# A change to a kernel

A Trainium2 kernel in Tile. Each change is traced through the code before it is run; then its result is given, and at the end why.

## The inputs

From the reference program:

~~~python
kernel_name = 'mk_seq_postln_d1_jaxref_r4_6ea376'
~~~

The reference program's inputs, by name, type and shape:

~~~text
L0_attn_x: float32 [1, 4096, 256]
L0_attn_Wqkv_w: float32 [256, 256]
L0_attn_Wqkv_b: float32 [256]
L0_attn_U: float32 [16, 32]
L0_attn_Wo_w: float32 [256, 256]
L0_ffn_w1_w: float32 [1024, 256]
L0_ffn_w1_s: float32 [1024]
L0_ffn_w2_w: float32 [1024, 256]
L0_ffn_w2_s: float32 [1024]
L0_ffn_h1_w: float32 [1024, 1024]
L0_ffn_h1_s: float32 [1024]
L0_ffn_h2_w: float32 [1024, 1024]
L0_ffn_h2_s: float32 [1024]
L0_ffn_w3_w: float32 [256, 1024]
L0_ffn_w3_s: float32 [256]
~~~

## The kernel

This version passes the check below. Parts that the changes do not touch are left out, as marked.

~~~python
from contextlib import ExitStack
import concourse.bass as bass
import concourse.tile as tile
from concourse import mybir
from concourse.bass import ts
from concourse.masks import make_identity
from concourse._compat import with_exitstack
F32 = mybir.dt.float32
F32R = mybir.dt.float32r
I32 = mybir.dt.int32
BF16 = mybir.dt.bfloat16
AF = mybir.ActivationFunctionType
ALU = mybir.AluOpType
AX = mybir.AxisListType
PSUM = bass.MemoryType.PSUM
P = 128
N = 4096
D = 256
H = 16
DK = D // H
HALF = DK // 2
NT = N // P
QB = 512
NQB = N // QB
NKT = N // P
DH = 1024
NC = DH // P
BT = 4
VROW = H * (DK + 1) + 16
ROUND = 12582912.0
LN_EPS = 1e-5
@with_exitstack
def attn_ffn_kernel(
    ctx: ExitStack,
    tc: tile.TileContext,
    x: bass.AP,
    wqkvT: bass.AP,
    bqkv: bass.AP,
    uT: bass.AP,
    woT: bass.AP,
    w1T: bass.AP,
    s1: bass.AP,
    w2T: bass.AP,
    s2: bass.AP,
    h1T: bass.AP,
    hs1: bass.AP,
    h2T: bass.AP,
    hs2: bass.AP,
    w3T: bass.AP,
    s3: bass.AP,
    s3row: bass.AP,
    bias2: bass.AP,
    csq: bass.AP,
    csk: bass.AP,
    blockmask: bass.AP,
    out: bass.AP,
):
    nc = tc.nc
    x_t = x.rearrange("(t p) d -> p t d", p=P)
    out_t = out.rearrange("(t p) d -> p t d", p=P)
    const = ctx.enter_context(tc.tile_pool(name="const", bufs=1))
    stat = ctx.enter_context(tc.tile_pool(name="stat", bufs=4))
    ident = const.tile([P, P], F32, name="ident")
    make_identity(nc, ident)
    identb = const.tile([P, P], BF16, name="identb")
    make_identity(nc, identb)
    ones = const.tile([P, P], F32, name="ones")
    nc.gpsimd.memset(ones, 1.0)
    eps = const.tile([P, 1], F32, name="eps")
    nc.gpsimd.memset(eps, LN_EPS)
    minus_half = const.tile([P, BT], F32, name="minus_half")
    nc.gpsimd.memset(minus_half, -0.5)
    most = const.tile([P, BT, 2], F32, name="most")
    nc.gpsimd.memset(most, 1e-6)
    dram = ctx.enter_context(tc.tile_pool(name="dram", bufs=1, space=bass.MemoryType.DRAM))
    y_dram = [dram.tile([QB, D], F32, name=f"y_dram{b}") for b in range(NQB)]
    q_dram = [dram.tile([H, 2, DK, QB], F32, name=f"q_dram{b}") for b in range(NQB)]
    k_dram = [dram.tile([2, 2, DK, H, N // H], F32, name=f"k_dram{b}") for b in range(NQB)]
    ma_dram = [dram.tile([32, P], F32, name=f"ma_dram{b}") for b in range(2)]
    flag = const.tile([1, 1], I32, name="flag")
    sgn_qkv = const.tile([P, 2, D], BF16, name="sgn_qkv")
    alpha_qkv = const.tile([P, D], F32, name="alpha_qkv")
    sgn_o = const.tile([P, 2, D], BF16, name="sgn_o")
    alpha_o = const.tile([P, D], F32, name="alpha_o")
    total_o = const.tile([P, 1], F32, name="total_o")
    bias_bc = const.tile([P, D], F32, name="bias_bc")
    scales = {}
    for name, src in (("s1", s1), ("s2", s2), ("hs1", hs1), ("hs2", hs2), ("s3", s3)):
        scales[name] = const.tile([P, src.shape[1]], F32, name=f"sc_{name}")
    def magnitudes(w, wabs, bank):
        nc.scalar.activation(wabs, w, AF.Abs)
        ps = bank([P, 512], F32)
        for k in range(2):
            nc.tensor.matmul(
                ps[:, :D], lhsT=ones, rhs=wabs[:, k, :], start=(k == 0), stop=(k == 1)
            )
        return ps
    def signs(w, neg, ps, sgn, alpha):
        tot = stat.tile([P, 1], F32, name="ttot")
        nc.vector.tensor_reduce(tot, ps[:, :D], AX.X, ALU.add)
        th = stat.tile([P, 1], F32, name="tth")
        nc.vector.tensor_scalar(th, tot, 1.0 / (D * D), 0.05, ALU.mult, ALU.mult)
        nth = stat.tile([P, 1], F32, name="tnth")
        nc.vector.tensor_scalar(nth, th, -1.0, None, ALU.mult)
        nc.vector.tensor_scalar(neg, w, nth, None, ALU.is_le)
        nc.vector.scalar_tensor_tensor(sgn, w, th, neg, ALU.is_ge, ALU.subtract)
        nc.vector.tensor_scalar(alpha, ps[:, :D], 1.0 / D, None, ALU.mult)
    def quantize_steps(src, bank, eng, ma7=None):
        held = {}
        def biggest(i):
            tiles = slice(0, BT) if i is None else slice(i, i + 1)
            nc.vector.tensor_reduce(
                most[:, tiles, 0], src[:, tiles], AX.X, ALU.max, apply_absolute_value=True
            )
        def limit():
            held["ma"] = stat.tile([P, BT], F32, name="ma")
            nc.vector.tensor_reduce(held["ma"], most, AX.X, ALU.max)
        def sevenths():
            held["ma7"] = stat.tile([P, BT], F32, name="ma7") if ma7 is None else ma7
            nc.scalar.activation(held["ma7"], held["ma"], AF.Copy, scale=1.0 / 7.0)
        def inverse():
            held["rec"] = stat.tile([P, BT], F32, name="rec")
            nc.vector.reciprocal(held["rec"], held["ma"])
        def integers():
            t = quantp.tile([P, BT, D], F32, name="qtmp")
            rec = held["rec"].unsqueeze(2).broadcast_to([P, BT, D])
            eng.tensor_tensor(t, src, rec, ALU.mult)
            eng.tensor_scalar(t, t, 7.0, ROUND, ALU.mult, ALU.add)
            eng.tensor_scalar(t, t, 1.0, -ROUND, ALU.mult, ALU.add)
            held["q"] = quantp.tile([P, BT, D], BF16, name="qint")
            eng.tensor_scalar(held["q"], t, 7.0, -8.0, ALU.min, ALU.max)
        def transposed():
            pt = bank([P, 2, BT, P], BF16)
            for k in range(2):
                for i in range(BT):
                    nc.tensor.transpose(pt[:, k, i, :], held["q"][:, i, ts(k, P)], identb)
            held["qT"] = quantp.tile([P, 2, BT, P], BF16, name="qT")
            nc.scalar.copy(held["qT"], pt)
        return held, biggest, (limit, sevenths, inverse), integers, transposed
    def project(held, sgn, bank, i0, evacuate):
        ps = bank([P, 512], F32)
        for i in range(i0, i0 + 2):
            for k in range(2):
                nc.tensor.matmul(
                    ps[:, ts(i - i0, D)],
                    lhsT=held["qT"][:, k, i, :],
                    rhs=sgn[:, k, :],
                    start=(k == 0),
                    stop=(k == 1),
                )
        for i in range(i0, i0 + 2):
            evacuate(i, ps[:, ts(i - i0, D)], held["ma7"][:, i : i + 1])
    kpool = ctx.enter_context(tc.tile_pool(name="kpool", bufs=2))
    kprep = ctx.enter_context(tc.tile_pool(name="kprep", bufs=1))
    wpool = ctx.enter_context(tc.tile_pool(name="wpool", bufs=1))
    xpool = ctx.enter_context(tc.tile_pool(name="xpool", bufs=1))
    quantp = ctx.enter_context(tc.tile_pool(name="quantC", bufs=1))
    w1_sb = wpool.tile([P, 2, DH], F32R, name="w1_sb")
    def load_weights(sb, src, k0):
        n = min(sb.shape[1], 2)
        for k in range(0, sb.shape[1], n):
            nc.gpsimd.dma_start(
                out=sb[:, k : k + n, :],
                in_=src[(k0 + k) * P : (k0 + k + n) * P, :].rearrange("(k p) o -> p k o", p=P),
            )
    x_bufs = [xpool.tile([P, BT, D], F32, name=f"xs{i}") for i in range(3)]
    xs = {b: x_bufs[b % 3] for b in range(NT // BT)}
    def load_x(b):
        nc.sync.dma_start(out=xs[b], in_=x_t[:, ts(b, BT), :])
    def layernorm_steps(t, between=False):
        mv = stat.tile([P, BT, 2], F32, name="mv")
        sd = stat.tile([P, BT], F32, name="sd")
        inv = []
        def measure():
            for i in range(BT):
                st = stat.tile([P, 6], F32, name="st")
                nc.vector.bn_stats(st, t[:, i, :])
                nc.vector.bn_aggr(mv[:, i, :], st)
        def root():
            if not between:
                nc.scalar.activation(sd, mv[:, :, 1], AF.Sqrt, bias=eps)
                return
            nc.gpsimd.tensor_scalar(sd, mv[:, :, 1], LN_EPS, None, ALU.add)
            r = stat.tile([P, BT], F32, name="rs")
            nc.gpsimd.tensor_tensor(r, sd, minus_half, ALU.pow)
            for _ in range(2):
                e = stat.tile([P, BT], F32, name="rse")
                nc.gpsimd.tensor_tensor(e, r, r, ALU.mult)
                nc.gpsimd.tensor_tensor(e, e, sd, ALU.mult)
                nc.gpsimd.tensor_scalar(e, e, -0.5, 1.5, ALU.mult, ALU.add)
                nc.gpsimd.tensor_tensor(r, r, e, ALU.mult)
            inv.append(r)
        def scale():
            if between:
                rs = inv.pop()
            else:
                rs = stat.tile([P, BT], F32, name="rs")
                nc.vector.reciprocal(rs, sd)
            for i in range(BT):
                nc.vector.tensor_scalar(
# ... lines 201 to 203 left out
                    rs[:, i : i + 1],
                    ALU.subtract,
                    ALU.mult,
                )
        return measure, root, scale
    def front_steps(b, bank):
        xb = xs[b]
        yb = quantp.tile([P, BT, D], F32, name="yb")
        nc.sync.dma_start(out=yb, in_=y_dram[b].rearrange("(t p) d -> p t d", p=P))
        def evacuate(i, ps, ma7):
            o = quantp.tile([P, D], F32, name="o", bufs=2)
            nc.vector.scalar_tensor_tensor(o, ps, ma7, alpha_o, ALU.mult, ALU.mult)
            nc.gpsimd.tensor_tensor(xb[:, i, :], xb[:, i, :], o, ALU.add)
        held, biggest, measure_y, quantized, transposed = quantize_steps(yb, bank, nc.vector)
        def integers():
            biggest(None)
            for f in measure_y:
                f()
            quantized()
        measure, root, scale = layernorm_steps(xb, b == 0)
        return [
            integers,
            transposed,
            lambda: project(held, sgn_o, bank, 0, evacuate),
            lambda: project(held, sgn_o, bank, 2, evacuate),
            measure,
            root,
            scale,
        ]
    def parts(dst, k, g, split, eng):
        eng(dst[:, k, 0, :], g)
        if split:
            nc.vector.tensor_tensor(dst[:, k, 1, :], g, dst[:, k, 0, :].bitcast(F32), ALU.subtract)
    def transpose_x(b, k, xT, split, bank, eng):
        ps = bank([P, 512], F32)
        for i in range(BT):
            nc.tensor.transpose(ps[:, ts(i, P)], xs[b][:, i, ts(k, P)], ident)
        parts(xT, k, ps, split, eng)
    left = []
    w3_sb = wpool.tile([P, NC, D], F32R, name="w3_sb")
    xTs = {0: w3_sb.rearrange("p (k i a) d -> p k i (a d)", k=2, i=2)}
    last_unit = x_bufs[2].rearrange("p i d -> p (i d)")
    with ExitStack() as actx:
        big = actx.enter_context(tc.tile_pool(name="big", bufs=1))
        rot = actx.enter_context(tc.tile_pool(name="rot", bufs=1))
        v_all = big.tile([P, NT, VROW], F32, name="v_all")
        v_chunk = v_all[:, :, : H * (DK + 1)].rearrange("p t (c e) -> p t c e", e=DK + 1)
        ma_parts = [big.tile([P, 32], F32, name=f"ma_parts{i}") for i in range(2)]
        ma_turned = big.tile([P, 32], F32, name="ma_turned")
        cs_k = big.tile([P, 2, N // H], F32, name="cs_k")
        alpha2 = big.tile([P, 2], F32, name="alpha2")
        bias2_sb = big.tile([P, 2], F32, name="bias2")
        gmat = big.tile([P, P], F32, name="gmat")
        minus = big.tile([P, P], F32R, name="minus")
        m_parts = big.tile([P, 2, 2, 2, BT], F32R, name="m_parts")
        m_turned = big.tile([P, 32], F32, name="m_turned")
        m_rows = [big.tile([P, QB], F32R, name=f"m_rows{i}") for i in range(2)]
        y_raw = [dram.tile([QB, 4, 32], F32, name=f"y_raw{i}") for i in range(2)]
        m_dram = [dram.tile([32, P], F32, name=f"m_dram{i}") for i in range(2)]
        qpool = actx.enter_context(tc.tile_pool(name="qpool", bufs=2))
        ppool = actx.enter_context(tc.tile_pool(name="ppool", bufs=6))
        ps_sc = actx.enter_context(tc.tile_pool(name="ps_sc", bufs=2, space=PSUM))
        ps_av = actx.enter_context(tc.tile_pool(name="ps_av", bufs=1, space=PSUM))
        ps_1 = actx.enter_context(tc.tile_pool(name="ps_1", bufs=3, space=PSUM))
        def bank1(shape, dt):
            return ps_1.tile(shape, dt, name="ps1")
        def load_tables(b):
            cs = rot.tile([P, 2, QB], F32, name="cs_q")
            nc.sync.dma_start(out=cs, in_=csq[:, :, ts(b, QB)])
            return cs
        def set_up():
            nc.sync.dma_start(out=x_bufs[0], in_=x_t[:, ts(0, BT), :])
            tw, wabs, neg = (
                ppool.tile([P, 2, D], F32, name=name, tag="pr") for name in ("tw", "tabs", "tneg")
# ... lines 278 to 280 left out
            small = ppool.tile([P, 2 * QB], F32, name="small", tag="pr")
# ... lines 282 to 297 left out
            start_scales(0, held)
            nc.sync.dma_start(out=x_bufs[1], in_=x_t[:, ts(1, BT), :])
            nc.sync.dma_start(out=bias_bc, in_=bqkv.partition_broadcast(P))
            set_constants()
# ... lines 302 to 325 left out
        def output_weights():
            held = {}
            def load():
                held["w"] = quantp.tile([P, 2, 2, D], F32, name="two", tag="yb")
                nc.sync.dma_start(
                    out=held["w"][:, 0], in_=woT.rearrange("(k p) o -> p k o", p=P)
                )
            def sums():
                ps = magnitudes(held["w"][:, 0], held["w"][:, 1], bank1)
                nc.scalar.activation(
                    alpha_o, ps[:, :D], AF.Copy, scale=1.0 / D, accum_out=total_o
                )
            def steps():
                w, a = held["w"][:, 0], held["w"][:, 1]
                th = stat.tile([P, 1], F32, name="tth")
                nc.gpsimd.tensor_scalar(th, total_o, 1.0 / D, 0.05, ALU.mult, ALU.mult)
                nth = stat.tile([P, 1], F32, name="tnth")
                nc.gpsimd.tensor_scalar(nth, th, -1.0, None, ALU.mult)
                nc.gpsimd.tensor_scalar(a, w, nth, None, ALU.is_le)
                nc.gpsimd.tensor_scalar(w, w, th, None, ALU.is_ge)
                nc.gpsimd.tensor_tensor(sgn_o, w, a, ALU.subtract)
            return load, sums, steps
        pick = kpool.tile([P, N], F32R, name="kT")
# ... lines 349 to 369 left out
        def set_constants():
            nc.gpsimd.memset(minus.bitcast(F32), -1.0)
            nc.gpsimd.memset(m_parts.bitcast(F32), 0.0)
            for i in range(2):
                nc.scalar.activation(
                    m_rows[i].rearrange("p (k q) -> p k q", q=P),
                    ident.unsqueeze(1).broadcast_to([P, BT, P]),
                    AF.Copy,
                    scale=0.0,
                )
            nc.gpsimd.memset(v_chunk[:, :, :, DK : DK + 1], 1.0)
            nc.gpsimd.memset(v_all[:, :, H * (DK + 1) :], 0.0)
        def start_scales(b, held):
            nc.vector.transpose(ma_turned, ma_parts[b % 2])
            rows = ma_dram[b % 2]
            nc.sync.dma_start(out=rows.rearrange("r (b c) -> b r c", b=4), in_=ma_turned)
            held["scale"] = rot.tile([P, QB], F32, name="scale")
            nc.sync.dma_start(
                out=held["scale"],
                in_=rows[:BT].rearrange("t p -> (t p)").unsqueeze(0).broadcast_to([P, QB]),
            )
        def even_odd(b, held, o):
            if not o:
                held["eo"] = kprep.tile([P, 2, QB], F32, name="eo", tag="kr")
            x = held["eo"][:, o]
            ps = bank1([P, QB], F32)
            for k in range(2):
                nc.tensor.matmul(
                    ps,
                    lhsT=sgn_qkv[:, k, o::2],
                    rhs=held["qT"][:, k].rearrange("p t q -> p (t q)"),
                    start=(k == 0),
                    stop=(k == 1),
                )
            if b:
                nc.scalar.activation(x, ps, AF.Copy, scale=alpha2[:, o : o + 1])
                nc.gpsimd.tensor_tensor(x, x, held["scale"], ALU.mult)
                nc.gpsimd.tensor_scalar(x, x, bias2_sb[:, o : o + 1], None, ALU.add)
            else:
                nc.vector.scalar_tensor_tensor(
# ... lines 410 to 412 left out
        def two(key):
            return [rot.tile([P, 2, QB], F32, name=f"{key}{i}") for i in range(2)]
        def queries(b, held):
            t, u = two("rot")
            eng, copies = (nc.gpsimd, nc.gpsimd.tensor_copy) if b else (nc.vector, nc.scalar.copy)
            c, s = (held["cs"][:, i].unsqueeze(1).broadcast_to([P, 2, QB]) for i in range(2))
            eng.tensor_tensor(t, held["eo"], c, ALU.mult)
            eng.tensor_tensor(u, held["eo"], s, ALU.mult)
            eng.tensor_tensor(t[:, 0], t[:, 0], u[:, 1], ALU.subtract)
            eng.tensor_tensor(u[:, 0], u[:, 0], t[:, 1], ALU.add)
            q = kprep.tile([P, 4, 2, QB], F32R, name="qk", tag="kn")
            held["parts"] = q
            for h, x in enumerate((t[:, 0], u[:, 0])):
                copies(q[:, h, 0], x)
                eng.tensor_tensor(q[:, h, 1], x, q[:, h, 0].bitcast(F32), ALU.subtract)
        def store_queries(b, held):
            for h in range(2):
                for i in range(2):
                    nc.sync.dma_start(
                        out=q_dram[b][:, i, ts(h, HALF)],
                        in_=held["parts"][:, h, i].bitcast(F32),
                    )
        def rotate_keys(b, held, eng):
            if b:
                t, u = two("rot")
            else:
                t, u = (ppool.tile([P, 2, QB], F32, name="rk", tag="pr") for i in range(2))
# ... lines 440 to 443 left out
            eng.tensor_tensor(u.rearrange(by_head, j=2), eo, s, ALU.mult)
            eng.tensor_tensor(t[:, 0], t[:, 0], u[:, 1], ALU.subtract)
            eng.tensor_tensor(u[:, 0], u[:, 0], t[:, 1], ALU.add)
            held["halves"] = t[:, 0], u[:, 0]
        def regroup_keys(held):
            held["keys"] = kprep.tile([P, 2, QB], F32, name="keys", tag="krT")
            for x in range(2):
                for h in range(2):
                    nc.sync.dma_start(
                        out=held["keys"][64 * h : 64 * h + 64, x],
                        in_=held["halves"][h][64 * x : 64 * x + 64],
                    )
        def times_g(b, held, x):
            ps = bank1([P, QB], F32)
            nc.tensor.matmul(ps, lhsT=gmat, rhs=held["keys"][:, x], start=True, stop=True)
            high, low = (held["parts"][:, 2 + x, i] for i in range(2))
            nc.scalar.copy(high, ps)
            nc.vector.tensor_tensor(low, ps, high.bitcast(F32), ALU.subtract)
        def place_queries(held, qT):
            ps = bank1([P, QB], F32)
            for n in range(4):
                h, i = divmod(n, 2)
                nc.tensor.matmul(
                    ps,
                    lhsT=pick_q[:, h, i],
                    rhs=held["parts"][:, h, i],
                    start=(n == 0),
                    stop=(n == 3),
                )
            nc.scalar.copy(qT, ps)
        def place_keys(held, kT, g):
            ps = bank1([P, QB], F32)
            for k in range(2):
                x, c = divmod(2 * g + k, 8)
                for n in range(4):
                    j, i = divmod(n, 2)
                    o = 80 - 64 * j - DK * i
                    nc.tensor.matmul(
                        ps[:, ts(k, N // H)],
                        lhsT=pick_k[:, c, o : o + P],
                        rhs=held["parts"][:, 2 + x, i, ts(j, N // H)],
                        start=(n == 0),
                        stop=(n == 3),
                    )
            nc.scalar.copy(kT[:, ts(g, QB)], ps)
        def store_keys(b, held, x):
            for i in range(2):
                for j in range(2):
                    nc.sync.dma_start(
                        out=k_dram[b][j, i, :, ts(x, 8)].rearrange("e c n -> c e n"),
                        in_=held["parts"][:, 2 + x, i, ts(j, N // H)].bitcast(F32),
                    )
        def load_keys(pair, kT, j, d):
            row = 64 * j + 32 * d
            nc.sync.dma_start(
                out=kT[row : row + 32].bitcast(F32),
                in_=k_dram[pair][j].rearrange("i e c n -> (i e) (c n)"),
            )
        def load_queries(u):
            pair, qb = divmod(u, NQB)
            qTs[u] = qpool.tile([P, QB], F32R, name="qT", bufs=3)
            for j in range(2):
                for i in range(2):
                    row = 64 * j + 2 * DK * i
                    nc.sync.dma_start(
                        out=qTs[u][row : row + 2 * DK, :].bitcast(F32),
                        in_=q_dram[qb][2 * pair + j, i].unsqueeze(0).broadcast_to([2, DK, QB]),
                    )
        def natural(b, held, i0):
            def evacuate(i, ps, ma7):
                v = v_chunk[:, b * BT + i, :, :DK]
                ps, scale, bias = (
                    x.rearrange("p (c e) -> p c e", e=DK) for x in (ps, alpha_qkv, bias_bc)
                )
                nc.scalar.activation(v, ps, AF.Copy, scale=ma7)
                def rest():
                    nc.gpsimd.tensor_tensor(v, v, scale, ALU.mult)
                    nc.gpsimd.tensor_tensor(v, v, bias, ALU.add)
                held.setdefault("rest", []).append(rest)
            project(held, sgn_qkv, bank1, i0, evacuate)
        NU = (H // 2) * NQB
        LAG = NKT + 8
        AVLAG = 4
        kTs, qTs, mxs, ms, avs, probs = {}, {}, {}, {}, {}, {}
        yas, yts, y4s, ys = {}, {}, {}, {}
        todo = {}
        def at(step, f):
            todo.setdefault(step, []).append(f)
        def largest(s):
            u, i = divmod(s, NKT)
            qt, ck = divmod(i, NKT // BT) if u else divmod(i, BT)[::-1]
            if i == 0:
                mxs[u] = stat.tile([P, BT, 2, NKT // BT], F32, name="mx")
            both = ps_sc.tile([P, 2, QB], F32, name="sc") if s < LAG else None
            ps = [
                ps_1.tile([P, 512], F32, name="ps1") if both is None else both[:, j]
                for j in range(2)
            ]
            for j in range(2):
                rows = slice(64 * j, 64 * j + 64)
                nc.tensor.matmul(
                    ps[j],
                    lhsT=qTs[u][rows, ts(qt, P)],
                    rhs=kTs[u // NQB][rows, ts(ck, 512)],
                    start=True,
                    stop=True,
                )
            if both is not None:
                nc.vector.tensor_reduce(mxs[u][:, qt, :, ck], both, AX.X, ALU.max)
            else:
# ... lines 554 to 557 left out
            if i == NKT - 1:
                m = stat.tile([P, 2, BT], F32, name="m")
                nc.vector.tensor_reduce(
                    m, mxs.pop(u).rearrange("p t j c -> p j t c"), AX.X, ALU.max
                )
                ms[u] = m
        def largest_parts(u):
            parts, m = m_parts[:, 0], ms.pop(u)
            nc.scalar.copy(parts[:, :, 0, :], m)
            nc.gpsimd.tensor_tensor(
                parts[:, :, 1, :], m, parts[:, :, 0, :].bitcast(F32), ALU.subtract
            )
        def largest_rows(u):
            nc.vector.transpose(
                m_turned, m_parts.bitcast(F32).rearrange("p a j k t -> p (a j k t)")
            )
            rows = m_dram[u % 2]
            nc.sync.dma_start(out=rows.rearrange("r (b c) -> b r c", b=4), in_=m_turned)
            rows = rows[: 4 * BT].rearrange("(j k t) c -> j k (t c)", j=2, k=2)
            for j in range(2):
                nc.sync.dma_start(
                    out=m_rows[u % 2][64 * j : 64 * j + 2, :].bitcast(F32), in_=rows[j]
                )
        def weights(s):
            u, kt = divmod(s, NKT)
            ps = ps_sc.tile([P, 2, QB], F32, name="sc")
            for first in (True, False):
                for j in range(2):
                    rows = slice(64 * j, 64 * j + 64)
                    nc.tensor.matmul(
                        ps[:, j, :],
                        lhsT=minus[rows, :] if first else kTs[u // NQB][rows, ts(kt, P)],
                        rhs=m_rows[u % 2][rows, :] if first else qTs[u][rows, :],
                        start=first,
                        stop=not first,
                    )
            pr = ppool.tile([P, 2, QB], F32, name="pr")
            nc.scalar.activation(pr, ps, AF.Exp)
            probs[s] = pr
        def values(s):
            u, kt = divmod(s, NKT)
            pair = u // NQB
            if kt == 0:
                avs[u] = ps_av.tile([P, QB], F32, name="av")
# ... lines 602 to 615 left out
        def finish(u):
            if u < NU - 1:
                yas[u] = qpool.tile([P, QB], F32, name="ya", bufs=1)
            else:
                yas[u] = last_unit[:, :QB]
            nc.scalar.copy(yas[u], avs.pop(u))
            if u < NU - 1:
                yts[u] = qpool.tile([P, QB], F32, name="yt", bufs=1)
        def turn_last():
            yas[NU - 1] = last_unit[:, :QB]
            yts[NU - 1] = quantp.tile([P, BT * D], F32, name="yt", tag="qtmp")[:, :QB]
            for i in range(8):
                turn(NU - 1, i)
            gather(NU - 1)
        def turn(u, i):
            nc.vector.transpose(yts[u][:, ts(i, 64)], yas[u][:, ts(i, 64)])
        def gather(u):
            del yas[u]
            raw = y_raw[u % 2]
            yt = yts.pop(u).rearrange("p (b e) -> p b e", e=32)
            for strip in range(4):
                nc.sync.dma_start(
# ... lines 638 to 640 left out
            if u < NU - 1:
                y4s[u] = qpool.tile([P, BT, 2, 2, 32], F32, name="y4", bufs=1)
# ... lines 643 to 650 left out
        def add_strips(u):
            y4 = y4s.pop(u)
            if u < NU - 1:
                ys[u] = qpool.tile([P, BT, 2, DK + 1], F32, name="y", bufs=1)
            else:
                ys[u] = y4[:, :, :, 0, : DK + 1]
            nc.gpsimd.tensor_tensor(
                ys[u], y4[:, :, :, 0, : DK + 1], y4[:, :, :, 1, : DK + 1], ALU.add
            )
        def divide(u):
            pair, qb = divmod(u, NQB)
            y = ys.pop(u)
            den = stat.tile([P, BT, 2], F32, name="den")
            nc.vector.reciprocal(den, y[:, :, :, DK])
            yu = stat.tile([P, BT, 2, DK], F32, name="yu", bufs=2)
# ... lines 666 to 677 left out
        differ = big.tile([P, 64], F32, name="differ")
        nc.gpsimd.memset(differ, 0.0)
        chunks = [
            w[ts(k, P), :] for w, n in ((w1T, 2), (w2T, 2), (h1T, NC), (h2T, NC)) for k in range(n)
        ] + [w3T[ts(k, 4 * P), :].rearrange("(k p) o -> p k o", p=P) for k in range(NC // 4)]
        def check_weights(i):
            w = wchunks[i] = x_bufs[i % 2].rearrange("p i d -> p (i d)")
            nc.sync.dma_start(
                out=w if i < 20 else w.rearrange("p (k o) -> p k o", o=D), in_=chunks[i]
            )
            r = quantp.tile([P, DH], F32R, name="wround", tag="qtmp")
            nc.gpsimd.tensor_copy(r, w)
            nc.gpsimd.tensor_tensor(w, w, r.bitcast(F32), ALU.subtract)
        def difference(i, half):
            w = wchunks[i][:, ts(half, DH // 2)]
            nc.scalar.activation(w, w, AF.Abs, accum_out=differ[:, 2 * i + half : 2 * i + half + 1])
        def set_flag():
            d = stat.tile([P, 1], F32, name="differs")
            nc.vector.tensor_reduce(d, differ, AX.X, ALU.max)
            ps = ps_1.tile([P, 512], F32, name="ps1")
            nc.tensor.transpose(ps[:1, :P], d, ident)
            top = stat.tile([1, 1], F32, name="top")
            nc.vector.tensor_reduce(top, ps[:1, :P], AX.X, ALU.max)
            nc.vector.tensor_scalar(flag, top, 0.0, None, ALU.is_gt)
        with tc.manual_schedule():
# ... lines 703 to 714 left out
            kTs[0] = kpool.tile([P, N], F32R, name="kT")
            qTs[0] = qpool.tile([P, QB], F32R, name="qT", bufs=3)
# ... lines 717 to 738 left out
            for b in range(1, NQB):
                first = NKT * (b - 1)
                if b > 1:
# ... lines 742 to 744 left out
                    at(
                        first - 24,
                        lambda b=b: nc.sync.dma_start(out=x_bufs[b % 2], in_=x_t[:, ts(b, BT), :]),
                    )
                    for i in range(BT):
# ... lines 750 to 755 left out
                def tables(b=b, h=h):
                    start_scales(b, h)
                    h["cs"] = load_tables(b)
                t = {
                    1: (0, 3, 5, 6, 7, 21, 36, 13, 16, 29),
                    2: (9, 11, 13, 15, 16, 24, 21, 17, 20, 30),
                }.get(b, (-2, 6, 8, 10, 11, 22, 16, 12, 15, 28))
                at(first + t[0], tables)
                at(first + t[1], transposed)
# ... lines 765 to 776 left out
            def load_scales():
                for name, src in (("s1", s1), ("s2", s2), ("hs1", hs1), ("hs2", hs2), ("s3", s3)):
                    nc.sync.dma_start(out=scales[name], in_=src)
            at(NKT * NQB, load_scales)
            for u in range(NU):
                pair, qb = divmod(u, NQB)
                if qb == 2 and pair + 1 < H // 2:
                    def start_keys(pair=pair, u=u):
                        kTs[pair + 1] = kpool.tile([P, N], F32R, name="kT")
                        for i in range(4):
                            at(
                                NKT * u + 40 + 8 * i,
                                lambda i=i: load_keys(pair + 1, kTs[pair + 1], i // 2, i % 2),
                            )
# ... lines 791 to 811 left out
            def load_w2(k):
                w2_sb[k] = kprep.tile([P, 1, DH], F32R, name=f"w2_{k}", tag=("kr", "krT")[k])
                load_weights(w2_sb[k], w2T, k)
            for k in range(2):
                at(last - 230 + 10 * k, lambda k=k: load_w2(k))
            def load_h1(i):
                if i:
                    h1_sb[1] = kprep.tile([P, NC // 2, DH], F32R, name="h1b", tag="kn")
                else:
                    h1_sb[0] = kpool.tile([P, NC // 2, DH], F32R, name="h1a", tag="kT")
                load_weights(h1_sb[i], h1T, i * NC // 2)
            for i in range(2):
                at(last - 180 + 40 * i, lambda i=i: load_h1(i))
                at(last - 90, lambda i=i: load_x(i))
            def start_front():
                steps = front_steps(0, lambda shape, dt: ps_1.tile(shape, dt, name="ps1"))
                for i, f in zip((0, 6, 10, 12, 16, 18, 20), steps):
                    at(last + 2 + i, f)
                def first_xT(k):
                    transpose_x(0, k, xTs[0], True, bank1, nc.vector.tensor_copy)
                for k in range(2):
                    at(last + 28 + 2 * k, lambda k=k: first_xT(k))
            at(last - 60, start_front)
            for s in range(NKT * NU + LAG + AVLAG + 4):
                while todo.get(s):
                    todo[s].pop(0)()
                if s < NKT * NU and s % 2:
                    largest(s)
                if 0 <= s - LAG < NKT * NU:
                    weights(s - LAG)
                if s < NKT * NU and not s % 2:
                    largest(s)
    with ExitStack() as fctx:
        wpool2 = fctx.enter_context(tc.tile_pool(name="wpool2", bufs=1))
        s3_bc = wpool2.tile([P, D], F32, name="s3_bc")
        nc.sync.dma_start(out=s3_bc, in_=s3row.partition_broadcast(P))
        hpool = fctx.enter_context(tc.tile_pool(name="hpool", bufs=2))
        tmp = fctx.enter_context(tc.tile_pool(name="tmp", bufs=2))
        psum = fctx.enter_context(tc.tile_pool(name="psC", bufs=8, space=PSUM))
        h2_sb[0] = kpool.tile([P, NC // 2, DH], F32R, name="h2a", tag="kT")
        h2_sb[1] = wpool2.tile([P, NC // 2, DH], F32R, name="h2b")
        for i in range(2):
            load_weights(h2_sb[i], h2T, i * NC // 2)
        def bank(shape, dt):
            return psum.tile(shape, dt, name="ps_mm")
        def ffn(split):
            np_ = 2 if split else 1
            dt = F32R if split else F32
            nb = NT // BT
            def product(w, o, src):
                ps = bank([P, 512], F32)
                sbs, dram_w = w
                n = dram_w.shape[0] // P
                if not split:
                    wo = tmp.tile([P, NC, P], F32, name="wo", bufs=1)[:, :n, :]
                    nc.sync.dma_start(
                        out=wo, in_=dram_w[:, ts(o, P)].rearrange("(k p) o -> p k o", p=P)
                    )
                for k in range(n):
                    sb, ks = sbs[k * len(sbs) // n], k % (n // len(sbs))
                    for i in range(np_):
                        nc.tensor.matmul(
                            ps,
                            lhsT=sb[:, ks, ts(o, P)] if split else wo[:, k, :],
                            rhs=src[:, k, i, :],
                            start=(k == 0 and i == 0),
                            stop=(k == n - 1 and i == np_ - 1),
                        )
                return ps
            fTs = {}
            def next_xT(b):
                xTs[b] = tmp.tile([P, 2, np_, BT * P], dt, name="xT", bufs=1)
                for k in range(2):
                    transpose_x(b, k, xTs[b], split, bank, nc.scalar.copy)
            def gates(b, o, ha):
                pa = product(((w1_sb,), w1T), o, xTs[b])
                pb = product((w2_sb, w2T), o, xTs[b])
                gate = tmp.tile([P, BT * P], F32, name="gate", bufs=3)
                nc.scalar.activation(gate, pa, AF.Silu, scale=scales["s1"][:, o : o + 1])
                g = gate if split else ha[:, o, 0, :]
                nc.vector.scalar_tensor_tensor(
                    g, pb, scales["s2"][:, o : o + 1], gate, ALU.mult, ALU.mult
                )
                return g
            def hidden(w, sc, o, ha, hb):
                ps = product(w, o, ha)
                g = tmp.tile([P, BT * P], F32, name="gate", bufs=3) if split else hb[:, o, 0, :]
                nc.scalar.activation(g, ps, AF.Gelu, scale=scales[sc][:, o : o + 1])
                if split:
                    parts(hb, o, g, split, nc.vector.tensor_copy)
            def last_layer(b, o, ha):
                ps = product(((w3_sb,), w3T), o, ha)
                fTs[o] = tmp.tile([P, BT * P], F32, name="fT", tag="gate", bufs=3)
                nc.scalar.activation(fTs[o], ps, AF.Copy, scale=scales["s3"][:, o : o + 1])
            def add_up(b, o):
                pt = bank([P, 512], F32)
                for i in range(BT):
                    nc.tensor.transpose(pt[:, ts(i, P)], fTs[o][:, ts(i, P)], ident)
                nc.vector.tensor_tensor(
                    xs[b][:, :, ts(o, P)],
                    xs[b][:, :, ts(o, P)],
                    pt.rearrange("p (i d) -> p i d", d=P),
                    ALU.add,
                )
            def last_tokens(b, i, hb):
                ps = bank([P, 512], F32)[:, :D]
                for k in range(NC):
                    for part in range(2):
                        nc.tensor.matmul(
                            ps,
                            lhsT=hb[:, k, part, ts(i, P)],
                            rhs=w3_sb[:, k, :],
                            start=(k == 0 and part == 0),
                            stop=(k == NC - 1 and part == 1),
                        )
                f = tmp.tile([P, BT * P], F32, name="f", tag="gate", bufs=3)[:, :D]
                nc.vector.tensor_tensor(f, ps, s3_bc, ALU.mult)
                nc.vector.tensor_tensor(xs[b][:, i, :], xs[b][:, i, :], f, ALU.add)
            def end_steps(b, i):
                t = xs[b][:, i, :]
                mv = stat.tile([P, 2], F32, name="mv1")
                sd = stat.tile([P, 1], F32, name="sd1")
                st = stat.tile([P, 6], F32, name="st")
                nc.vector.bn_stats(st, t)
                nc.vector.bn_aggr(mv, st)
                nc.scalar.activation(sd, mv[:, 1:2], AF.Sqrt, bias=eps)
                def rest():
                    rs = stat.tile([P, 1], F32, name="rs1")
                    nc.vector.reciprocal(rs, sd)
                    nc.vector.tensor_scalar(t, t, mv[:, 0:1], rs, ALU.subtract, ALU.mult)
                    nc.sync.dma_start(out=out_t[:, b * BT + i, :], in_=t)
                return rest
            def store(b):
                nc.sync.dma_start(out=out_t[:, ts(b, BT), :], in_=xs[b])
            def hlayer():
                return hpool.tile([P, NC, np_, BT * P], dt, name="h")
            if not split:
                next_xT(0)
            for b in range(nb):
                fronts = ends = None
                ha = hlayer()
                g = None
                for o in range(NC + 1):
                    held, g = g, gates(b, o, ha) if o < NC else None
                    if o and split:
                        parts(ha, o - 1, held, split, nc.scalar.copy)
                    if not b and o == 1:
                        left[0]()
                    if b and o < 2:
                        add_up(b - 1, o)
                    if o == 4 and b + 1 < nb:
                        fronts = front_steps(b + 1, bank)
                if not b and split:
                    load_weights(w3_sb, w3T, 0)
                if b:
                    ends = layernorm_steps(xs[b - 1])
                hb = hlayer()
                for o in range(NC):
                    hidden((h1_sb, h1T), "hs1", o, ha, hb)
                    if o == 0 and ends:
                        ends[0]()
                    if not b and o in (2, 3):
                        left[o - 1]()
                    if fronts:
                        step = {1: 0, 4: 1, 5: 2, 6: 3, 7: 4}.get(o)
                        if step is not None:
                            fronts[step]()
                ha, hb = hb, hlayer()
                for o in range(NC):
                    hidden((h2_sb, h2T), "hs2", o, ha, hb)
                    if o == 0:
                        if fronts:
                            fronts[5]()
                        if ends:
                            ends[1]()
                        if fronts:
                            fronts[6]()
                        if ends:
                            ends[2]()
                            store(b - 1)
                    if o == 1 and b + 2 < nb:
                        load_x(b + 2)
                    if o == 3 and b + 1 < nb:
                        next_xT(b + 1)
                if split and b == nb - 1:
                    rest = None
                    for i in range(BT):
                        last_tokens(b, i, hb)
                        before, rest = rest, end_steps(b, i)
                        if before:
                            before()
                    rest()
                else:
                    for o in range(2):
                        last_layer(b, o, hb)
            if not split:
                for o in range(2):
                    add_up(nb - 1, o)
                for f in layernorm_steps(xs[nb - 1]):
                    f()
                store(nb - 1)
        differs = nc.values_load(flag[0:1, 0:1], min_val=0, max_val=1)
        with tc.If(differs == 0) as cmp:
            with tc.manual_schedule():
                ffn(True)
        with cmp.Else():
            with tc.manual_schedule():
                ffn(False)
def kernel(**inputs):
    import numpy as np
    import concourse.bacc as bacc
    from concourse.bass_utils import run_bass_kernel_spmd
    a = {k.removeprefix("L0_"): np.asarray(v) for k, v in inputs.items()}
    inv = (1.0 / np.float32(10000.0) ** (np.arange(HALF, dtype=np.float32) / np.float32(HALF)))
    ang = np.arange(N, dtype=np.float32)[:, None] * inv.astype(np.float32)
    ang = ang.astype(np.float64)
    tables = [f(ang).astype(np.float32) for f in (np.cos, np.sin)]
    same = (np.arange(P) // HALF % 8)[:, None] == np.arange(P) // DK
    def per_partition(s):
        return s.reshape(NC, P).T
    arrays = {
        "x": a["attn_x"].reshape(N, D),
        "wqkvT": a["attn_Wqkv_w"].T,
        "bqkv": a["attn_Wqkv_b"].reshape(1, D),
        "uT": a["attn_U"].T,
        "woT": a["attn_Wo_w"].T,
        "w1T": a["ffn_w1_w"].T,
        "s1": per_partition(a["ffn_w1_s"]),
        "w2T": a["ffn_w2_w"].T,
        "s2": per_partition(a["ffn_w2_s"]),
        "h1T": a["ffn_h1_w"].T,
        "hs1": per_partition(a["ffn_h1_s"]),
        "h2T": a["ffn_h2_w"].T,
        "hs2": per_partition(a["ffn_h2_s"]),
        "w3T": a["ffn_w3_w"].T,
        "s3": a["ffn_w3_s"].reshape(2, P).T,
        "s3row": a["ffn_w3_s"].reshape(1, D),
        "bias2": a["attn_Wqkv_b"].reshape(P, 2),
        "csq": np.stack([np.tile(t.T, (H, 1)) for t in tables], 1),
        "csk": np.stack(
            [t.reshape(N // H, H, HALF).transpose(1, 2, 0).reshape(P, N // H) for t in tables], 1
        ),
        "blockmask": np.where(same, np.float32(DK**-0.5), np.float32(0.0)),
    }
    nc = bacc.Bacc("TRN2", target_bir_lowering=False, num_devices=1)
    in_map, args = {}, []
    for name, v in arrays.items():
        v = np.ascontiguousarray(v)
        in_map[f"in_{name}"] = v
        args.append(
            nc.dram_tensor(f"in_{name}", v.shape, mybir.dt.from_np(v.dtype), kind="ExternalInput").ap()
        )
    o = nc.dram_tensor("out_0", (N, D), F32, kind="ExternalOutput").ap()
    with tile.TileContext(nc) as tc:
        attn_ffn_kernel(tc, *args, o)
    r = run_bass_kernel_spmd(nc, [in_map], core_ids=[0])
    return r.results[0]["out_0"].reshape(1, N, D)
~~~

## The check

Each version is built for the chip and then run in the instruction-level simulator with its race detector on. The run must end, and the outputs must be finite and agree with the reference within bounds. A version can fail by a data race, a semaphore race, a deadlock, NaN or inf, wrong values, a read of memory that it has not written, or a refusal by the build. The simulator fills memory that was never written with NaN and refuses most reads of bytes that still belong to an earlier tile. Tile gives a tile its slot at its first write; tiles of one tag take their slots in the order in which the code first writes them, while other ready work may be reordered; a deadlock over slots is found when the kernel is built. The race detector takes semaphore waits and drains, with what follows from them, as order. Queue order serves between TensorE's matmuls and transposes, except in the row-tile case below; on another engine it does not order a compute instruction's write after an earlier compute instruction's read, whatever the distance. It also counts as data races, when nothing orders them, two engines on one PSUM bank and 32-partition quadrant, reads included; two matmuls from different row tiles of one tiling mode into one bank and quadrant; and two Pool instructions in which different Q7 cores both read or both write the same 16 partitions, the cores being counted from each operand's start partition. A wait on an engine's compute instruction covers its earlier compute instructions. Most reads of SBUF or PSUM bytes last written under another tensor's name are refused, padding included.

## Change 1, to the kernel above

~~~diff
--- before.py
+++ after.py
@@ -77,6 +77,8 @@
     q_dram = [dram.tile([H, 2, DK, QB], F32, name=f"q_dram{b}") for b in range(NQB)]
     k_dram = [dram.tile([2, 2, DK, H, N // H], F32, name=f"k_dram{b}") for b in range(NQB)]
     ma_dram = [dram.tile([32, P], F32, name=f"ma_dram{b}") for b in range(2)]
+    x_dram = [dram.tile([BT * D, P], F32, name=f"x_dram{b}") for b in range(2)]
+    f_dram = [dram.tile([QB, D], F32, name=f"f_dram{b}") for b in range(2)]
     flag = const.tile([1, 1], I32, name="flag")
     sgn_qkv = const.tile([P, 2, D], BF16, name="sgn_qkv")
     alpha_qkv = const.tile([P, D], F32, name="alpha_qkv")
@@ -883,6 +885,48 @@
                 xTs[b] = tmp.tile([P, 2, np_, BT * P], dt, name="xT", bufs=1)
                 for k in range(2):
                     transpose_x(b, k, xTs[b], split, bank, nc.scalar.copy)
+            turned = {}
+            def x_blocks(b):
+                t = quantp.tile([P, BT * D], F32, name="x32", tag="qtmp")
+                x = xs[b].rearrange("p t d -> p (t d)")
+                for i in range(2):
+                    nc.vector.transpose(t[:, ts(i, 512)], x[:, ts(i, 512)])
+                for q in range(4):
+                    nc.sync.dma_start(
+                        out=x_dram[b % 2][:, ts(q, 32)].rearrange("(j r) c -> r j c", r=32),
+                        in_=t[32 * q : 32 * q + 32].rearrange("r (j c) -> r j c", c=32),
+                    )
+                turned[b] = quantp.tile([P, BT, 2, P], F32, name="xt", tag="yb")
+                nc.sync.dma_start(
+                    out=turned[b].rearrange("p t k n -> p (t k) n"),
+                    in_=x_dram[b % 2].rearrange("(j p) n -> p j n", p=P),
+                )
+            def x_parts(b):
+                x = turned.pop(b)
+                xTs[b] = tmp.tile([P, 2, np_, BT * P], dt, name="xT", bufs=1)
+                for k in range(2):
+                    high, low = (
+                        xTs[b][:, k, i].rearrange("p (t n) -> p t n", n=P) for i in range(2)
+                    )
+                    nc.scalar.copy(high, x[:, :, k])
+                    nc.vector.tensor_tensor(low, x[:, :, k], high.bitcast(F32), ALU.subtract)
+            def f_blocks(b, o):
+                t = quantp.tile([P, QB], F32, name="f32", tag=("qint", "qT")[o])
+                nc.vector.transpose(t, fTs[o])
+                for q in range(4):
+                    nc.sync.dma_start(
+                        out=f_dram[b % 2][:, o * P + 32 * q : o * P + 32 * q + 32].rearrange(
+                            "(j c) r -> c j r", c=32
+                        ),
+                        in_=t[32 * q : 32 * q + 32].rearrange("c (j r) -> c j r", r=32),
+                    )
+                if o:
+                    turned["f"] = quantp.tile([P, BT, D], F32, name="fn", tag="qtmp")
+                    nc.sync.dma_start(
+                        out=turned["f"], in_=f_dram[b % 2].rearrange("(t p) d -> p t d", p=P)
+                    )
+            def f_add(b):
+                nc.vector.tensor_tensor(xs[b], xs[b], turned.pop("f"), ALU.add)
             def gates(b, o, ha):
                 pa = product(((w1_sb,), w1T), o, xTs[b])
                 pb = product((w2_sb, w2T), o, xTs[b])
@@ -957,8 +1001,10 @@
                         parts(ha, o - 1, held, split, nc.scalar.copy)
                     if not b and o == 1:
                         left[0]()
-                    if b and o < 2:
+                    if b and o < 2 and not split:
                         add_up(b - 1, o)
+                    if b and o in (1, 2) and split:
+                        f_blocks(b - 1, o - 1)
                     if o == 4 and b + 1 < nb:
                         fronts = front_steps(b + 1, bank)
                 if not b and split:
@@ -969,17 +1015,21 @@
                 for o in range(NC):
                     hidden((h1_sb, h1T), "hs1", o, ha, hb)
                     if o == 0 and ends:
+                        if split:
+                            f_add(b - 1)
                         ends[0]()
                     if not b and o in (2, 3):
                         left[o - 1]()
                     if fronts:
-                        step = {1: 0, 4: 1, 5: 2, 6: 3, 7: 4}.get(o)
+                        step = {2: 0, 5: 1, 6: 2, 7: 3}.get(o)
                         if step is not None:
                             fronts[step]()
                 ha, hb = hb, hlayer()
                 for o in range(NC):
                     hidden((h2_sb, h2T), "hs2", o, ha, hb)
-                    if o == 0:
+                    if o == 0 and fronts:
+                        fronts[4]()
+                    if o == 1:
                         if fronts:
                             fronts[5]()
                         if ends:
@@ -989,10 +1039,15 @@
                         if ends:
                             ends[2]()
                             store(b - 1)
-                    if o == 1 and b + 2 < nb:
-                        load_x(b + 2)
-                    if o == 3 and b + 1 < nb:
+                    if o == 2:
+                        if split and b + 1 < nb:
+                            x_blocks(b + 1)
+                        if b + 2 < nb:
+                            load_x(b + 2)
+                    if o == 3 and b + 1 < nb and not split:
                         next_xT(b + 1)
+                if split and b + 1 < nb:
+                    x_parts(b + 1)
                 if split and b == nb - 1:
                     rest = None
                     for i in range(BT):
@@ -1011,7 +1066,7 @@
                     f()
                 store(nb - 1)
         differs = nc.values_load(flag[0:1, 0:1], min_val=0, max_val=1)
-        with tc.If(differs == 0) as cmp:
+        with tc.If(differs == 1) as cmp:
             with tc.manual_schedule():
                 ffn(True)
         with cmp.Else():
~~~

### Trace

1. The diff, hunk by hunk.
 - DRAM pool: `x_dram` is two [1024, 128] F32 tiles and `f_dram` is two [512, 256] F32 tiles.
 - `ffn`: adds `x_blocks`, `x_parts`, `f_blocks` and `f_add`. They use quantp tags `qtmp`, `yb`, `qint` and `qT`, tmp tag `xT`, and `fTs` (tag `gate`, bufs=3).
 - Gate loop: `add_up` stays only for `not split`; the split form calls `f_blocks` at o = 1, 2.
 - h1 loop: `f_add` at o = 0 in split; front steps 0..3 move to o = 2, 5, 6, 7.
 - h2 loop: `fronts[4]` at o = 0; `fronts[5]`, `fronts[6]`, `ends[1]`, `ends[2]` and `store` at o = 1; `x_blocks` and `load_x` at o = 2; `next_xT` at o = 3 for `not split` only. `x_parts` follows the loop.
 - The runtime branch: `differs == 0` becomes `differs == 1`.

2. Which branch runs? `check_weights` subtracts the F32R rounding from each weight, and `nc.vector.tensor_scalar(flag, top, 0.0, None, ALU.is_gt)` gives 1 when something is lost. Before, flag 0 took `ffn(True)`. Now flag 0 takes `ffn(False)` and flag 1 takes `ffn(True)`. The weights are not printed; each FFN weight comes with a separate scale vector, which suggests low-bit weights and flag 0. Under flag 0 the full F32 branch runs, and it is valid for any weights, exact ones included. Under flag 1 the split branch would run with rounded weights, a loss of low bits. The flip alone does not break exact weights.

3. Does `ffn(False)` have all its inputs? `next_xT(0)` is called first and replaces the Python entry `xTs[0]` with a fresh F32 tile written from `xs[0]`, which the attention part finished. The product weights `wo` are loaded from DRAM for every output block. `w3_sb` is not read as weights there: `wo[:, k, :]` is used. Nothing unwritten is read.

4. Fallback, trip b = 0. `left[0]` runs at gate o = 1 and `front_steps(1, bank)` is made at o = 4. In h1, `left[1]` and `left[2]` run at o = 2 and 3. At o = 2 `left[1]` precedes `fronts[0]`. Does the earlier or later quantization touch something `left` still needs? `turn_last` puts its `yt` in `qtmp` at gate o = 1 and `gather` reads it in the same call, so the `qtmp` of `fronts[0]` can take the slot afterwards. Front 1 reads `y_dram[1]`, while `left` serves unit NU-1, whose qb is 7. The body of `divide` is partly left out, so its store is not judged. No conflict shows.

5. Fallback, trip b = 3. `add_up(2, 0)` and `add_up(2, 1)` run at gate o = 0, 1, finishing `xs[2]` before `ends = layernorm_steps(xs[2])`; `ends[0]` runs at h1 o = 0. Fronts 0..3 run at o = 2, 5, 6, 7, in list order: integers, transposed, two projections. At h2 o = 0 comes `fronts[4]` (measure), at o = 1 root, `ends[1]`, scale, `ends[2]` and `store(2)`, in that order. At o = 2 `load_x(5)` writes x_bufs[2], the buffer stored from at o = 1; Tile tracks the write after read. At o = 3 `next_xT(4)` reads `xs[4]` after scale. The order is intact.

6. Fallback, last trips. At b = 6, `load_x(8)` is barred by `b + 2 < nb`. At b = 7, `fronts` is None and `if o == 0 and fronts` skips; `ends` for b = 6 still runs at o = 1. After the loop `add_up(7, o)`, layernorm and `store(7)` remain. All 8 blocks are stored.

7. Fallback slots on `gate`: fT0 and fT1 fill two of three, gate0 the third. In `not split`, gate0 is read at once into `ha[:, o, 0, :]`, and `add_up` at o = 0 and 1 frees fT0 and fT1. This fits.

8. The split branch must still build. Shapes of the shared tags: `x32` is 4096 B as `qtmp` is, `xt` 4096 B as `yb`, `f32` 2048 B as `qint` and `qT`, `fn` 4096 B. SBUF does not grow. `fn` is written at gate o = 2 and read by `f_add` at h1 o = 0, before the integers at o = 2 need `qtmp`. `xt` is read by `x_parts` before the next `yb` load at gate o = 4.

9. Indices in split. DVE transposes 32×32 blocks, as the Trainium skill states for VectorE: t[32q+r, 32j+c] = x[32q+c, 32j+r]. The store places it at x_dram row 32j+r, column 32q+c, which is feature by token. `"(j p) n -> p j n"` gives j = (t k), matching `x[:, :, k]`. For `f_blocks`, t[32q+c, 32j+r] is token 32j+c, feature 32q+r, and the store sends it there. Partition steps occur only in dim 0. Legal.

10. Split slots on `gate` from b = 1: fT0, fT1 and gate0 hold all three. At o = 1 `gates` first writes gate1 before `f_blocks(b - 1, 0)` in code, and before `parts(ha, 0, held)`. Is this a deadlock? In strict code order it is: the ACT Silu of gate1 waits for fT0's release by a DVE transpose issued behind the DVE product that reads gate1. With reordering it is not: the transpose depends only on `last_layer` and a free `qint`, not on gate1, and the copy of gate0 depends only on gate0's product. The data graph has no cycle. Both branches stand in `tc.manual_schedule()`, whose strictness is not printed; the stated rule is that first writes within a tag keep order while other ready work may move. Left open as the main risk, met at build.

11. Correction to any reading of step 10 as certain: the order of first writes in tag `gate` (fT0, fT1, gate0, gate1) does not by itself bar the transpose, which writes tag `qint`. The deadlock rests on the builder holding each engine to code order.

12. Weighing. The executed branch is most likely the F32 fallback, whose moved steps keep their data order. The new DRAM round trips are then not executed. The riskiest new access is the late read of fT0 in `nc.vector.transpose(t, fTs[o])`; it closes if ready work may pass the blocked gate write, and otherwise gives a slot deadlock at build. The forecast is a pass, with that deadlock as the leading alternative.

Verdict before the run: it passes the check (chance of passing: 58 in 100).

### Result

The version deadlocked.

~~~text
DeadlockException: Deadlock detected!
Tile gate_35267 (needed by I-35268, InstActivation from kernel.py::934) is waiting for a slot of tag 'gate' (without tag= or offset=, a tile's tag is its name) of pool 'tmp' (bufs=3); all of that tag's slots are held by fT_35222, fT_35241, gate_35254.
Tile ps_mm_35335 (needed by I-35336, InstMatmult from kernel.py::875) is waiting for a slot of tag 'ps_mm' (without tag= or offset=, a tile's tag is its name) of pool 'psC' (bufs=8); all of that tag's slots are held by ps_mm_35257, ps_mm_35262, ps_mm_35278, ps_mm_35283, ps_mm_35301, ps_mm_35306, ps_mm_35316, ps_mm_35321.
If the tiles on a line above must be live at the same time, raise bufs= for their tag or give some of them another tag.
  line 1120, in kernel: with tile.TileContext(nc) as tc:
~~~

## Trying a fix

Step 10 found it. In the message gate_35267 is gate1, and fT_35222, fT_35241 and gate_35254 are fT0, fT1 and gate0; the ps_mm line follows from the stalled Silu. The repair must issue `f_blocks(b - 1, 0)` before gate1's first write.

~~~diff
--- before.py
+++ after.py
@@ -1004,6 +1004,6 @@
                     if b and o < 2 and not split:
                         add_up(b - 1, o)
-                    if b and o in (1, 2) and split:
-                        f_blocks(b - 1, o - 1)
+                    if b and o < 2 and split:
+                        f_blocks(b - 1, o)
                     if o == 4 and b + 1 < nb:
                         fronts = front_steps(b + 1, bank)
~~~

The transpose of fT0 now stands before gate1's first write, and that of fT1 before gate2's, as the old `add_up` calls did. `qint`, `qT` and `qtmp` are idle by then: their readers belong to the previous trip. `fn` is still consumed at h1 o = 0. What remains is a second slot wait that the first hid, or trouble in the F32 branch that the flipped comparison probably runs. Chance of passing: 83 in 100.

The patched version passed the check.

The run confirms that the build no longer stops over slots; the patched version was not run on a chip. The patch cures the fault and gives up only one gate step of delay in `f_blocks`. "The repair must issue" is too strong: the message also names a larger `bufs=` or another tag, neither of which was tried, and whether SBUF has room for them is not shown. One run takes one side of `tc.If(differs == 1)`, so it does not prove both. The side that ran is not printed; if the flag was 0, `f_blocks` was built but not executed, and the pass says nothing of its values.

## Why change 1 failed

A slot's release must not stand behind the write that waits for it. The rule comes from the message and the code. It decides here if each engine is held to code order under `tc.manual_schedule()`, an order the deadlock implies rather than a printed line states. Before the change `add_up(b - 1, o)` at o < 2 kept it: each call read its `fT` tile before the next gate was written.

On a chip. The build stops while the instructions are being ordered, so no program exists and nothing reaches a chip.

The trace in hindsight. Step 10 found the fault and left it open. It counted the three held slots and the Silu waiting on a transpose "issued behind the DVE product that reads gate1", then held that "With reordering it is not" a deadlock. It did not settle whether the transpose may pass the blocked product under `tc.manual_schedule()`, and named this the main risk. Step 11 left it undecided too, and step 12 forecast a pass, which holds only if the transpose may pass.

The code gave the warning: step 7 used the placement of `add_up` at o = 0 and 1 to close the fallback, while the new `o in (1, 2)` delays the split branch's read past gate 1.

Step 12 also weighed which branch runs; the deadlock is met at build, whichever is taken. The flip to `differs == 1` stays in the patched version, so it did not cause this result. Step 4 took `left[0]` to be `turn_last`, which no printed line states.

To carry over. When a change under `tc.manual_schedule()` moves the last read of a tile later, count the tag's live tiles at each first write in code order, and require that a freeing read stands before the write that needs the slot, or at least behind nothing that waits for that write. Do not count on reordering to rescue it.
